# A change to a kernel

A Trainium2 kernel in raw Bass. Each change is traced through the code before it is run; then its result is given, and at the end why.

## The inputs

The reference program's inputs, by name, type and shape:

~~~text
x: float32 [8, 128, 128]
ctx_1024: float32 [8, 77, 128]
mask_1x1xSxS2_bk1: bool [1, 1, 128, 77]
L0_attn_ln_gamma: float32 [128]
L0_attn_ln_beta: float32 [128]
L0_attn_w_qkv: float32 [128, 384]
L0_attn_b_qkv: float32 [384]
L0_attn_w_out: float32 [128, 128]
L0_attn_b_out: float32 [128]
L0_xattn_Wq: float32 [128, 128]
L0_xattn_Wkv: float32 [128, 256]
L0_xattn_Wp: float32 [128, 128]
L0_xattn_bp: float32 [128]
L0_xattn_ln_g: float32 [8]
L0_xattn_ln_b: float32 [8]
L0_ffn_gate_w: float32 [8, 128]
L0_ffn_down_w: float32 [8, 64, 128]
L0_ffn_down_b: float32 [8, 64]
L0_ffn_up_w: float32 [8, 128, 64]
L0_ffn_up_b: float32 [8, 128]
L1_attn_ln_w: float32 [128]
L1_attn_ln_b: float32 [128]
L1_attn_r_w1: float32 [128, 64]
L1_attn_r_b1: float32 [64]
L1_attn_r_w2: float32 [64, 1]
L1_attn_r_b2: float32 [1]
L1_attn_Wq: float32 [128, 128]
L1_attn_bq: float32 [128]
L1_attn_Wk: float32 [128, 128]
L1_attn_bk: float32 [128]
L1_attn_Wv: float32 [128, 128]
L1_attn_bv: float32 [128]
L1_attn_Wo: float32 [128, 128]
L1_attn_bo: float32 [128]
L1_attn_in_w: float32 [128, 512]
L1_attn_conv_w: float32 [256, 4]
L1_attn_conv_b: float32 [256]
L1_attn_xproj_w: float32 [256, 40]
L1_attn_dt_w: float32 [8, 256]
L1_attn_dt_b: float32 [256]
L1_attn_A_log: float32 [256, 16]
L1_attn_Dp: float32 [256]
L1_attn_out_w: float32 [256, 128]
L1_xattn_W_q: float32 [128, 128]
L1_xattn_W_k: float32 [128, 128]
L1_xattn_W_v: float32 [128, 128]
L1_xattn_W_o: float32 [128, 128]
L1_ffn_gate_w: float32 [128, 8]
L1_ffn_Wg: float32 [8, 128, 256]
L1_ffn_Wu: float32 [8, 128, 256]
L1_ffn_Wd: float32 [8, 256, 128]
~~~

## The kernel

This version passes the check below. Parts that the changes do not touch are left out, as marked.

~~~python
from contextlib import ExitStack
import math
import numpy as np
import concourse.bass as bass
from concourse import mybir
F32 = mybir.dt.float32
BF16 = mybir.dt.bfloat16
U8 = mybir.dt.uint8
ALU = mybir.AluOpType
ACT = mybir.ActivationFunctionType
AX = mybir.AxisListType
B, T, D = 8, 128, 128
H, HD = 16, 8
G = 4
J = H // G
NU = B * G
NC = 77
# ... lines 18 to 27 left out
EPS = 1e-5
MASKED = -1e30
K_PARTS = [(0, 32), (32, 64), (64, 96)] + [(n, n + 8) for n in range(96, B * H, 8)]
class Ring:
    def __init__(self, banks, full, copied, jobs):
        self.banks, self.full, self.copied, self.jobs = banks, full, copied, jobs
        self.index = {name: n for n, name in enumerate(jobs)}
# ... lines 35 to 48 left out
    def wait_copied(self, eng, *names):
        eng.wait_ge(self.copied, max(self.index[n] for n in names) + 1)
# ... lines 51 to 53 left out
class Count:
    def __init__(self, sem):
        self.sem, self.n = sem, 0
    def then(self, ins):
# ... lines 58 to 65 stand in the diff
        self.Wo, self.XB, self.Xout, self.masked = Wo, XB, Xout, masked
        self.scores_ready = sem(f"{name}_scores_ready")
        self.max_ready = sem(f"{name}_max_ready")
        self.part_ready = sem(f"{name}_part_ready")
        self.flipped_ready = sem(f"{name}_flipped_ready")
        self.flipped_copied = sem(f"{name}_flipped_copied")
        self.shifted_ready = sem(f"{name}_shifted_ready")
        self.exp_ready = sem(f"{name}_exp_ready")
# ... lines 74 to 78 left out
        self.proj_ready = sem(f"{name}_proj_ready")
        self.residual_ready = sem(f"{name}_residual_ready")
        self.stats_ready = sem(f"{name}_stats_ready")
        self.var_ready = sem(f"{name}_var_ready")
        self.eps_ready = sem(f"{name}_eps_ready")
# ... lines 84 to 97 stand in the diff
            + ["xnT.0", "xnT.1", "router.0", "router.1", "srow.0", "srow.1", "W5T", "xprojT", "Wdt.0", "Wdt.1", "k5.0", "k5.1", "v5.0", "v5.1", "xpT.0", "xpT.1"]
            + ["qa", "ka", "permT.0", "permT.1"] + [f"conv.{h}.{c}" for h in range(2) for c in range(2)]
            + [f"delta.{h}.{c}" for h in range(2) for c in range(2)] + [f"z.{h}.{c}" for h in range(2) for c in range(2)]
# ... lines 101 to 108 left out
def _build(nc, ctx, a, out):
    def sb(name, shape, dt=F32):
        return ctx.enter_context(nc.sbuf_tensor(name, shape, dt))
    def sem(name):
        return ctx.enter_context(nc.semaphore(name))
    PS = ctx.enter_context(nc.psum_tensor("PS", [128, 8, 512], F32))
    ident = sb("ident", [128, 128])
    identb = sb("identb", [128, 128], BF16)
    before = sb("before", [128, 128])
    after = sb("after", [128, 128])
    colnum = sb("colnum", [128, 128])
    slot_base = sb("slot_base", [128, 1])
    groupmask = sb("groupmask", [128, G])
    headmask = sb("headmask", [128, J])
    spread8 = sb("spread8", [E0, E0 * BN])
    BT = sb("BT", [128, NH * B * TS // 256, DS])
    earlier = sb("earlier", [8, 8, 8])
# ... lines 126 to 134 left out
    gbpick = sb("gbpick", [128, 2, HD])
    gb2 = sb("gb2", [128, 2])
    ctxN = sb("ctxN", [128, B, D])
    untransposed = sb("untransposed", [128, 12 * D])
    W5 = untransposed[:, 0:4 * D].rearrange("p (i n) -> p i n", i=4)
    W5T = sb("W5T", [128, 4, D])
    mask8 = sb("mask8", [128, NC], U8); maskneg = sb("maskneg", [128, NC], BF16)
    maskf = sb("maskf", [128, NC]); nmasked = sb("nmasked", [128, 1]); anykey = sb("anykey", [128, 1])
    gate3 = sb("gate3", [E0, D]); gate3T = sb("gate3T", [128, E0])
    down3 = untransposed[:, 4 * D:8 * D].rearrange("p (i n) -> p i n", i=4)
    down3T = sb("down3T", [128, 4 * 128]); downb3 = sb("downb3", [128, 4])
    up3 = untransposed[:, 8 * D:12 * D].rearrange("p (e c) -> p e c", e=E0)
    up3T = sb("up3T", [128, 4, D]); upb3 = sb("upb3", [128, D])
# ... lines 148 to 159 left out
    X = [sb(f"X{i}", [128, B, D]) for i in range(2)]
    XH = sb("XH", [128, B, D])
    XB = sb("XB", [128, B, D])
    xT = sb("xT", [128, B, T])
    ctxT = sb("ctxT", [128, B, NC])
    qT = sb("qT", [128, B, T])
    big = sb("big", [128, J * B * T + B * H * VW])
    kM1 = big[:, 0:J * B * T].rearrange("p (j b t) -> p j b t", j=J, b=B)
    V1 = big[:, J * B * T:].rearrange("p (b h w) -> p b h w", b=B, h=H)
    kM2 = sb("kM2", [128, J, B, NC]); V2full = sb("V2", [128, B * H * VW]); V2 = V2full[0:NC].rearrange("p (b h w) -> p b h w", b=B, h=H)
    kM5 = sb("kM5", [128, J, B, NC]); V5 = sb("V5", [NC, B, H, VW])
    mb1 = sb("mb1", [128, J]); sc2 = sb("sc2", [128, J]); sh2 = sb("sh2", [128, J]); mb4 = sb("mb4", [128, J])
# ... lines 172 to 176 left out
    PT = att[:].rearrange("p (i g j t) -> p i g j t", i=2, g=G, j=J)
    mxp = sb("mxp", [128, 3, G, 32]); negsel = sb("negsel", [128, J, T], BF16); selc = sb("selc", [128, J])
    flipped = sb("flipped", [128, 2, 2 * T])
    outT = sb("outT", [128, G, 128]); rs = sb("rs", [128, 2, H]); oN = sb("oN", [128, 2, D])
    R = sb("R", [128, B, D]); st = sb("st", [128, B, 6]); mv = sb("mv", [128, B, 2]); ve = sb("ve", [128, B]); rstd = sb("rstd", [128, B])
# ... lines 182 to 195 left out
    at1 = Attention(sem, "at1", T, 1 / math.sqrt(HD), kM1, V1, Wo1[:], XB, X[1])
    at2 = Attention(sem, "at2", NC, math.sqrt(HD), kM2, V2, Wp2[:], XB, X[0])
    at5 = Attention(sem, "at5", NC, 1 / math.sqrt(HD), kM5, V5, W5T[:, 3, :], X[0], X[1], masked=True)
    def upper(t):
        a = t[:].bitcast(BF16)
        if len(t.shape) == 4:
            return a.rearrange("p a b (n k) -> p a b n k", k=2)[:, :, :, :, 1]
        return a.rearrange("p a (n k) -> p a n k", k=2)[:, :, :, 1]
    def bank4(i, p=128):
        return PS[0:p, i, :].rearrange("p (b t) -> p b t", b=4)
# ... lines 206 to 208 left out
    def row(ap, p=128):
        return ap.rearrange("(o n) -> o n", o=1).to_broadcast([p, ap.shape[0]])
    loads = {
# ... lines 212 to 218 left out
        "ctx": [(ctxN[0:NC], a["ctx_1024"].rearrange("b t d -> t b d"))],
        "kv2": [(Wkv2[:], a["L0_xattn_Wkv"])],
        "l2": [(Wq2[:], a["L0_xattn_Wq"]), (Wp2[:], a["L0_xattn_Wp"]),
               (bp2[:], row(a["L0_xattn_bp"]))]
              + [(gbrow2[:, c, :], row(a[n])) for c, n in enumerate(("L0_xattn_ln_g", "L0_xattn_ln_b"))],
        "l5": [(W5[:, i, :], a[f"L1_xattn_W_{n}"]) for i, n in enumerate("qkvo")]
              + [(mask8[:], a["mask_1x1xSxS2_bk1"].bitcast(U8).rearrange("(q k) -> q k", k=NC))],
        "l3": [(gate3[:], a["L0_ffn_gate_w"]),
               (down3, a["L0_ffn_down_w"].rearrange("(t e) c d -> (e c) t d", e=2)),
               (downb3[:], a["L0_ffn_down_b"].rearrange("(t e) c -> (e c) t", e=2)),
               (up3, a["L0_ffn_up_w"].rearrange("e d c -> d e c")), (upb3[0:E0], a["L0_ffn_up_b"])],
        "l4": [(lnwb4[:, 0:1], col(a["L1_attn_ln_w"])), (lnwb4[:, 1:2], col(a["L1_attn_ln_b"])),
               (rw1[:], a["L1_attn_r_w1"]), (rb1[:], col(a["L1_attn_r_b1"])), (rw2[:], a["L1_attn_r_w2"]),
# ... lines 232 to 234 left out
              + [(Wqkvo4[:, i, :], a[f"L1_attn_W{n}"]) for i, n in enumerate("qkvo")],
        "bc4": [(posbias[TS:T, :], row(a["L1_attn_bo"], KSEL))],
        "ssm": [(inw4[:], a["L1_attn_in_w"]),
                (convw[:], a["L1_attn_conv_w"].rearrange("(o n) c -> o n c", o=1).to_broadcast([128, DIN, DC])),
# ... lines 239 to 250 left out
    def load(eng, *keys):
        for k in keys:
            for dst, src in loads[k]:
                eng.dma_start(dst, src, allow_slow_non_contiguous=True).then_inc(ld[k], 16)
# ... lines 255 to 267 left out
    qTflat = qT[:].rearrange("p b t -> p (b t)")
# ... lines 269 to 311 left out
    def _(sp):
# ... lines 313 to 318 left out
        for s in range(DS):
            if s >= NCS:
                sp.wait_ge(event("hC_ready"), NH * (s - NCS + 1))
            sp.dma_start(Csb[s % NCS], Cdram[s:s + 1, :].to_broadcast([128, W768])).then_inc(event(f"C{s % NCS}_loaded"), 16)
        sp.wait_ge(dring.full, dring.index["dl.1"] + 1)
# ... lines 324 to 332 left out
    def _(pool):
        P_ = nc.gpsimd
        def step(ins):
            pool.wait_ge(pool_step.sem, pool_step.then(ins))
        def affine(t, op, pattern, multiplier=1):
            return P_.affine_select(out=t, in_=t, compare_op=op, fill=1.0, base=0, pattern=pattern,
                                    channel_multiplier=multiplier)
        P_.memset(ident[:], 0.0)
        P_.memset(neg_half[:], -0.5)
        P_.memset(half_bh[:], -0.5)
        P_.memset(upb3[:], 0.0).then_inc(event("upb_zero"), 1)
        step(P_.memset(eps_col[:], EPS))
        affine(ident[:], ALU.not_equal, [[-1, 128]]).then_inc(const_ready, 1)
        pool.wait_ge(const_ready, 1)
        P_.memset(identb[:], 0.0)
        P_.memset(before[:], 0.0)
        P_.memset(after[:], 0.0)
        P_.memset(earlier[:], 0.0)
        P_.memset(mxp[:], 0.0).then_inc(event("mxp_zero"), 1)
        step(P_.memset(spread8[:], 1.0))
        affine(identb[:], ALU.not_equal, [[-1, 128]])
        affine(before[:], ALU.is_ge, [[1, 128]], -1)
        affine(after[:], ALU.is_ge, [[-1, 128]])
        affine(earlier[:], ALU.is_ge, [[-1, 8], [1, 8]], 0)
        def value_ones(*values):
            for v in values:
                ins = P_.memset(v[:, :, :, HD:VW], 0.0)
            step(ins)
            for v in values:
                ins = P_.memset(v[:, :, :, HD:HD + 1], 1.0)
            ins.then_inc(event("v_ones"), 1)
        powers = Count(ln_rstd)
        def rstds():
            for c in range(2):
                pool.wait_ge(ln_var, powers.n + 1)
                h = slice(c * HB, (c + 1) * HB)
                powers.then(P_.tensor_tensor(out=rstd[:, h], in0=ve[:, h], in1=neg_half[:], op=ALU.pow))
        def attention_pool(at, later=None):
            for b in range(B):
                pool.wait_ge(at.eps_ready, b + 1)
                P_.tensor_tensor(out=rstd[:, b:b + 1], in0=ve[:, b:b + 1], in1=neg_half[:, 0:1], op=ALU.pow)\
# ... lines 374 to 376 left out
        def wide(bias):
            return bias[:].rearrange("p (o n) -> p o n", o=1).to_broadcast([128, B, D])
        rstds()
        P_.iota(colnum[:], pattern=[[1, 128]], base=0, channel_multiplier=0, allow_small_or_imprecise_dtypes=True)
        P_.iota(slot_base[:], pattern=[[0, 1]], base=TS, channel_multiplier=1, allow_small_or_imprecise_dtypes=True)
        P_.memset(xpT[:, :, 0:DC - 1], 0.0)
        P_.memset(cT[:], 0.0)
        P_.tensor_tensor(out=spread8[:].rearrange("p (e c) -> p e c", e=E0), in0=spread8[:].rearrange("p (e c) -> p e c", e=E0),
                         in1=ident[0:E0, 0:E0].rearrange("p (e o) -> p e o", o=1).to_broadcast([E0, E0, BN]), op=ALU.mult)
        value_ones(V1)
        value_ones(V2)
        def key_squares():
            dring.wait_copied(pool, "kv.3")
            P_.tensor_tensor(out=sq[0:NC], in0=qc[0:NC], in1=qc[0:NC], op=ALU.mult).then_inc(event("k_sq"), 1)
# ... lines 391 to 398 left out
        def residual1():
            loaded(pool, "x0", "x1", "a1")
            step(P_.tensor_tensor(out=XB[:], in0=X[0][:], in1=X[0][:], op=ALU.add))
            P_.tensor_tensor(out=XB[:], in0=XB[:], in1=wide(bo1), op=ALU.add).then_inc(at1.xb_ready, 1)
        def residual2():
            loaded(pool, "l2")
            P_.tensor_tensor(out=XB[:], in0=X[1][:], in1=wide(bp2), op=ALU.add).then_inc(at2.xb_ready, 1)
# ... lines 406 to 411 left out
        pool.wait_ge(aring.full, aring.index["k2.1"] + 1)
        P_.tensor_tensor(out=sq[:, 0:HB], in0=qc[:, 0:HB], in1=qc[:, 0:HB], op=ALU.mult).then_inc(event("q_sq"), 1)
# ... lines 414 to 420 left out
        for c in range(2):
            h = slice(c * HB, (c + 1) * HB)
            pool.wait_ge(event("ve4_ready"), c + 1)
            P_.tensor_tensor(out=rstd4[:, h], in0=ve4[:, h], in1=neg_half[:], op=ALU.pow).then_inc(event("rstd4_ready"), 1)
        for c in range(2):
            h = slice(c * HB, (c + 1) * HB)
            P_.tensor_tensor(out=rstd[:, h], in0=ve[:, h], in1=neg_half[:], op=ALU.pow).then_inc(event("rstd3_ready"), 1)
        pool.wait_ge(event("equal_scores"), 1)
        P_.tensor_tensor(out=eq, in0=eq, in1=before[:].rearrange("p (o t) -> p o t", o=1).to_broadcast([128, B, T]),
                         op=ALU.mult).then_inc(event("equal_earlier"), 1)
# ... lines 431 to 433 left out
        P_.tensor_tensor(out=qGa, in0=qTa.rearrange("p (o b) k -> p o b k", o=1).to_broadcast([128, G, B, KSEL]),
                         in1=groupmask[:].rearrange("p (g o q) -> p g o q", o=1, q=1).to_broadcast([128, G, B, KSEL]),
                         op=ALU.mult).then_inc(event("qa_copies"), 1)
        aring.wait_copied(pool, "conv.1.1")
        for h in range(NH):
            P_.tensor_scalar(out=xD[:, h * W768:(h + 1) * W768], in0=xc[:, h, :], scalar1=Dp[:, h:h + 1], scalar2=None,
                             op0=ALU.mult).then_inc(event("xD_ready"), 1)
        for n in range(NH * DS - 1):
# ... lines 442 to 446 left out
            P_.tensor_tensor(out=hC[n % NHC], in0=hst[n % NHS], in1=Csb[s % NCS], op=ALU.mult)\
# ... lines 448 to 452 left out
    def _(act):
        A_ = nc.scalar.activation
        def step(ins):
            act.wait_ge(act_step.sem, act_step.then(ins))
        def copy_out(name, dst, view, func=ACT.Identity, **kw):
            A_(dst, view(aring.take(act, name)), func, **kw).then_inc(aring.copied, 1)
        def masked(name, dst, view, scale, shift):
            i = aring.take(act, name)
            for j in range(J):
                ins = A_(dst(j), view(i), ACT.Identity, scale=scale[:, j:j + 1],
# ... lines 463 to 466 left out
        def bank_ctx(i):
            return PS[:, i, 0:HB * NC].rearrange("p (b n) -> p b n", b=HB)
        def half(t, c):
            return t[:, c * HB:(c + 1) * HB, :]
        def attention_scalar(at, between):
            nk = at.nk
            def exponentials(i, groups):
                if i >= 2:
# ... lines 475 to 481 stand in the diff
                    exponentials(i, (0, 1))
                if 0 <= i - 1 < B:
                    act.wait_ge(at.pv_done, i)
# ... lines 485 to 496 stand in the diff
        def table(func):
            k = next(tables)
            A_(table_out[:, k:k + 1], eps_col[:], func)
# ... lines 500 to 503 left out
        for c in range(2):
            copy_out(f"x0T.{c}", half(xT, c), bank4, scale=gamma1[:], bias=beta1[:])
        loaded(act, "a1")
        act.wait_ge(event("small1"), 1)
        for c in range(2):
            copy_out(f"q1.{c}", half(qT, c), bank4, bias=bqk1[:, 0:1])
            if c == 0:
                masked("k1.0", lambda j: kM1[:, j, 0:HB, :], bank4, headmask, mb1)
        table(ACT.Exp)
        def x1_half():
            copy_out("x1T.0", half(xT, 0), bank4)
            copy_out("down3T", down3T[:], bank_full)
        def mixture_weights():
            copy_out("up3T", up3T[:], bank4)
            copy_out("gate3T", gate3T[:], lambda i: PS[:, i, 0:E0])
        attention_scalar(at1, {B: x1_half, B + 1: mixture_weights})
        copy_out("x1T.1", half(xT, 1), bank4)
        act.wait_ge(event("small2"), 1)
        def key2_copies(c):
            masked(f"k2.{c}", lambda j: kM2[:, j, c * HB:(c + 1) * HB, :], bank_ctx, sc2, sh2)
# ... lines 524 to 526 left out
        A_(hr0[:], hss[:], ACT.Sqrt, scale=1.0 / HD, bias=eps_col[:]).then_inc(event("q_std"), 1)
        table(ACT.Exp)
        key2_copies(1)
        for c in range(2):
            copy_out(f"q2T.{c}", half(qT, c), bank4, scale=gb2[:, 0:1], bias=gb2[:, 1:2])
        attention_scalar(at2, {B: lambda: copy_out("x2T.0", half(xT, 0), bank4)})
        dring.wait_copied(act, "logits8")
        A_(g8[:], g8[:], ACT.Exp).then_inc(event("gate3_exp"), 1)
# ... lines 535 to 566 left out
        A_(Pa, Pa, ACT.Exp, scale=1 / math.sqrt(HD)).then_inc(event("pa_exp"), 1)
        loaded(act, "ssm")
        A_(Aneg[:], Alog[:], ACT.Exp).then_inc(event("a_exp"), 1)
# ... lines 570 to 572 left out
        for h in range(NH):
            for c in range(2):
# ... lines 575 to 577 left out
                A_(sp_relu[:, h, w], PS[:, i, 0:W384], ACT.Relu, bias=dtb[:, h:h + 1]).then_inc(aring.copied, 1)
            act.wait_ge(aring.copied, aring.emptied)
            A_(sp_exp[:, h, :], sp_abs[:, h, :], ACT.Exp, scale=-1.0).then_inc(event("sp_exp"), 1)
        for h in range(NH):
            act.wait_ge(event("sp_exp"), h + 1)
            A_(sp_log[:, h, :], sp_exp[:, h, :], ACT.Ln, bias=1.0).then_inc(event("sp_log"), 1)
# ... lines 584 to 587 left out
        def decay(n):
# ... lines 589 to 593 left out
            A_(dA[n % NDA].rearrange("p (b t) -> p b t", b=B)[:, :, 1:TS],
               delta[:, h, :].rearrange("p (b t) -> p b t", b=B)[:, :, 1:TS],
               ACT.Exp, scale=Aneg[:, h, s:s + 1]).then_inc(event("dA_ready"), 1)
        def scale(s):
# ... lines 598 to 621 left out
        A_(zs[:], zs[:], ACT.Silu).then_inc(event("z_ready"), 1)
# ... lines 623 to 627 left out
        for k in range(E1 * NI * 2):
            if k == NI * 2:
                dring.wait_copied(act, "logits6")
                A_(aff[:], aff[:], ACT.Exp).then_inc(event("aff_exp"), 1)
# ... lines 632 to 634 left out
            A_(silu6[k % 4], PS[:, k % 2, :], ACT.Silu).then_inc(event("silu_ready"), 1)
    @block.vector
    def _(dve):
        V_ = nc.vector
        def step(ins):
            dve.wait_ge(dve_step.sem, dve_step.then(ins))
# ... lines 641 to 647 left out
        def norm_stats(src, c):
            for b in range(c * HB, (c + 1) * HB):
                ins = V_.bn_stats(st[:, b, :], src[:, b, :])
            step(ins)
            for b in range(c * HB, (c + 1) * HB):
                ins = V_.bn_aggr(mv[:, b, :], st[:, b, :])
            step(ins)
            var_sent.then(V_.tensor_scalar(ve[:, c * HB:(c + 1) * HB], mv[:, c * HB:(c + 1) * HB, 1], EPS, None, ALU.add))
        def norm_apply(src, dst, done, c):
            norm_apply.taken += 1
            dve.wait_ge(ln_rstd, norm_apply.taken)
            for b in range(c * HB, (c + 1) * HB):
                ins = V_.tensor_scalar(dst[:, b, :], src[:, b, :], mv[:, b, 0:1], rstd[:, b:b + 1],
                                       ALU.subtract, ALU.mult)
            ins.then_inc(event(done), 1)
        norm_apply.taken = 0
        def centre(W, k):
            w = W.rearrange("p (h d) -> p h d", h=H)
            step(V_.tensor_reduce(wmean[:, k, :], w, axis=AX.X, op=ALU.add))
            step(V_.tensor_scalar(wmean[:, k, :], wmean[:, k, :], 1.0 / HD, None, ALU.mult))
            return V_.tensor_tensor(w, w, wmean[:, k, :].rearrange("p (h o) -> p h o", o=1).to_broadcast([128, H, HD]),
                                    ALU.subtract)
        def head_sums(rows, squares, sums):
            dve.wait_ge(event(squares), 1)
            V_.tensor_reduce(hss[0:rows], sq[0:rows].rearrange("p b (h d) -> p (b h) d", d=HD), axis=AX.X,
                             op=ALU.add).then_inc(event(sums), 1)
            dve.wait_ge(event(sums), 1)
            V_.tensor_scalar(hvar[0:rows], hss[0:rows], 1.0 / HD, EPS, ALU.mult, ALU.add).then_inc(event(sums), 1)
            dve.wait_ge(event(sums), 2)
        def head_scale(rows, rstds, done):
            V_.tensor_tensor(sq[0:rows].rearrange("p b (h d) -> p (b h) d", d=HD),
                             qc[0:rows].rearrange("p b (h d) -> p (b h) d", d=HD),
                             rstds[0:rows].rearrange("p (n o) -> p n o", o=1).to_broadcast([rows, B * H, HD]),
                             ALU.mult).then_inc(event(done), 1)
        def attention_vector(at, between):
            nk = at.nk
            def maximum(b, g):
                dve.wait_ge(at.scores_ready, G * b + g + 1)
# ... lines 686 to 692 stand in the diff
                    dve.wait_ge(at.max_ready, G * (b + 1))
                else:
                    dve.wait_ge(at.part_ready, 2 * b + 1)
                whole = mxp[:, b % 3, :, J * k:J * (k + 1)]
                V_.tensor_tensor(mxp[:, b % 3, :, J * (k + 1):J * (k + 2)], whole, upper(mxp)[:, b % 3, :, J * k:J * (k + 1)],
# ... lines 698 to 712 stand in the diff
                        dve.wait_ge(at.normed, n - 1)
                    ins = V_.reciprocal(rs[:, n % 2, :].rearrange("p (h o) -> p h o", o=1), o[:, :, HD:HD + 1])
                    if at.masked:
# ... lines 716 to 724 stand in the diff
                        dve.wait_ge(at.flipped_ready, n + 2)
                    V_.tensor_tensor(oN[:, n % 2, :].rearrange("p (h d) -> p h d", h=H), o[:, :, 0:HD],
                                     rs[:, n % 2, :].rearrange("p (h o) -> p h o", o=1).to_broadcast([128, H, HD]),
# ... lines 728 to 753 stand in the diff
            return v.rearrange("p (b o) -> p b o", o=1).to_broadcast(shape)
        dve.wait_ge(const_ready, 1)
        dve.wait_ge(event("mxp_zero"), 1)
        step(V_.tensor_reduce(headmask[:], ident[:].rearrange("p (g j d) -> p j g d", g=G, j=J), axis=AX.XY, op=ALU.add))
        V_.tensor_reduce(groupmask[:], ident[:].rearrange("p (g c) -> p g c", g=G), axis=AX.X, op=ALU.add)\
            .then_inc(event("groupmask"), 1)
        step(V_.tensor_reduce(selc[:], ident[:].rearrange("p (g n j) -> p j g n", g=G, j=J)[:, :, :, 0:3], axis=AX.XY, op=ALU.add))
        V_.tensor_scalar(negsel[:], selc[:].rearrange("p (j o) -> p j o", o=1).to_broadcast([128, J, T]), -1.0, None,
                         ALU.mult).then_inc(event("negsel"), 1)
# ... lines 763 to 772 left out
        for p in range(4):
            kv = PS[0:NC, take(f"kv.{p}"), :].rearrange("p (b n) -> p b n", b=2)
            V_.tensor_copy(qc[0:NC, 2 * p:2 * p + 2, :], kv[:, :, 0:D])
            V_.tensor_copy(V2[:, 2 * p:2 * p + 2, :, 0:HD], kv[:, :, D:2 * D].rearrange("p b (h d) -> p b h d", h=H))\
                .then_inc(dring.copied, 1)
        for c in range(2):
            if c:
                i = take("k1.1")
                for j in range(J):
                    ins = V_.tensor_scalar(kM1[:, j, HB:B, :], bank4(i), headmask[:, j:j + 1], mb1[:, j:j + 1],
# ... lines 783 to 785 left out
            V_.tensor_tensor(V1[:, c * HB:(c + 1) * HB, :, 0:HD],
                             bank4(i).rearrange("p b (h d) -> p b h d", h=H),
                             bv1[:].rearrange("p (o h d) -> p o h d", o=1, h=H).to_broadcast([128, HB, H, HD]),
                             ALU.add).then_inc(dring.copied, 1)
        def weights2():
            loaded(dve, "l2")
            centre(Wq2[:], 1).then_inc(event("w2_centred"), 1)
            step(V_.tensor_reduce(dmask[:], ident[:].rearrange("p (h d) -> p d h", d=HD), axis=AX.X, op=ALU.add))
            step(V_.tensor_tensor(gbpick[:], gbrow2[:], dmask[:].rearrange("p (o d) -> p o d", o=1).to_broadcast([128, 2, HD]),
                                  ALU.mult))
            step(V_.tensor_reduce(gb2[:], gbpick[:], axis=AX.X, op=ALU.add))
            V_.tensor_scalar(sc2[:], headmask[:], gb2[:, 0:1], None, ALU.mult)
            V_.tensor_scalar(sh2[:], headmask[:], gb2[:, 1:2], None, ALU.mult).then_inc(event("small2"), 1)
        def weights5():
            loaded(dve, "l5")
            V_.tensor_scalar(maskneg[:], mask8[:], MASKED, None, ALU.mult)
            step(V_.tensor_reduce(nmasked[:], mask8[:], axis=AX.X, op=ALU.add))
            step(V_.tensor_scalar(anykey[:], nmasked[:], float(NC), None, ALU.is_lt))
        def key_variances():
            head_sums(NC, "k_sq", "k_ss")
        attention_vector(at1, {-1: key_variances, 2: weights2, 3: weights5})
        dve.wait_ge(event("k_rstd"), len(K_PARTS))
        head_scale(NC, hr1, "kn_ready")
        dve.wait_ge(event("kn_ready"), 1)
        for c in range(2):
            V_.tensor_copy(half(qc, c), bank4(take(f"q2.{c}"))).then_inc(dring.copied, 1)
        dring.wait_copied(dve, "q2.1")
        dve.wait_ge(aring.full, aring.index["k2.1"] + 1)
# ... lines 814 to 823 left out
        for c in range(2):
            if c:
                V_.tensor_copy(half(xT, 1), bank4(take("x2T.1"))).then_inc(dring.copied, 1)
# ... lines 827 to 829 left out
            V_.tensor_reduce(pooledT[:, c * HB:(c + 1) * HB], half(xT, c), axis=AX.X, op=ALU.add)\
                .then_inc(event("pooled"), 1)
        i = take("logits8")
        step(V_.tensor_reduce(m8[:], PS[0:8, i, 0:8], axis=AX.X, op=ALU.max))
        V_.tensor_scalar(g8[:], PS[0:8, i, 0:8], m8[:], 1.0 / T, ALU.subtract, ALU.mult).then_inc(dring.copied, 1)
        dve.wait_ge(event("gate3_exp"), 1)
        step(V_.tensor_reduce(m8[:], g8[:], axis=AX.X, op=ALU.add))
        step(V_.reciprocal(m8[:], m8[:]))
        step(V_.tensor_scalar(g8[:], g8[:], m8[:], None, ALU.mult))
        other = g8[:].rearrange("p (o f) -> p o f", o=1).to_broadcast([8, 8, 8])
        own = g8[:].rearrange("p (e o) -> p e o", o=1).to_broadcast([8, 8, 8])
# ... lines 841 to 860 left out
        for c in range(2):
            h = slice(c * HB, (c + 1) * HB)
            V_.tensor_tensor(half(R, c), half(X[0], c), bank4(take(f"up.{c}")), ALU.add).then_inc(dring.copied, 1)
# ... lines 864 to 871 left out
            V_.scalar_tensor_tensor(ve4[:, h], ve[:, h], EPS, mv[:, h, 1], ALU.mult, ALU.add).then_inc(event("ve4_ready"), 1)
# ... lines 873 to 981 left out
        for c in range(2):
            i = take(f"dl.{c}")
            V_.scalar_tensor_tensor(half(R, c), half(X[1], c), 2.0, bank4(i), ALU.mult, ALU.add).then_inc(dring.copied, 1)
# ... lines 985 to 990 left out
        V_.tensor_copy(half(xT, 1), bank4(take("x5T.1"))).then_inc(dring.copied, 1)
        dve.wait_ge(at5.x_ready, B)
        for e in range(E1 + 1):
# ... lines 994 to 1013 left out
            if e >= 1:
                p = e - 1
                for c in range(2):
# ... lines 1017 to 1024 left out
                    if p == E1 - 1:
                        dve.wait_ge(event("summed"), B * p + HB * (c + 1))
                        norm_stats(R, c)
        for c in range(2):
            norm_apply(R, X[0], "out_ready", c)
    @block.tensor
    def _(pe):
        M_ = nc.tensor.matmul
# ... lines 1033 to 1038 left out
        def keep_busy(bank, n):
            for _ in range(n):
                M_(PS[:, bank, :], identb[:], negsel[:].rearrange("p j t -> p (j t)"), start=True, stop=True)
        def transposes(name, srcs, rows, cols, ring=aring, ready=None, idle=0):
# ... lines 1043 to 1046 left out
            for k, src in enumerate(srcs):
                ins = nc.tensor.transpose(PS[0:cols, i, k * rows:(k + 1) * rows], src, ident[0:rows, 0:rows])
            ins.then_inc(ring.full, 1)
        def product(ring, name, lhsT, rhs, rows=128, cols=512):
            i = fill(ring, name)
            M_(PS[0:rows, i, 0:cols], lhsT, rhs, start=True, stop=True).then_inc(ring.full, 1)
        def row_products(ring, name, lhsTs, rhs, rows=128, width=D):
            i = fill(ring, name)
            for k, lhsT in enumerate(lhsTs):
                ins = M_(PS[0:rows, i, k * width:(k + 1) * width], lhsT, rhs, start=True, stop=True)
# ... lines 1057 to 1061 left out
            for c in range(2):
                transposed_half(stage, c, X_, ready, per_half, idle=0 if c else idle)
        def attention_tensor(at, between, idle):
            nk = at.nk
# ... lines 1066 to 1097 stand in the diff
                for g in range(G):
                    pe.wait_ge(at.exp_ready, G * b + g + 1)
                    for j in range(J):
                        ins = M_(PS[32 * j:32 * j + 32, 6, 128 * g:128 * g + 128], at.V[0:nk, b, J * g + j, :],
# ... lines 1102 to 1116 stand in the diff
            aring.drain(pe)
            scores(0)
            dring.drain(pe)
# ... lines 1120 to 1122 left out
            flips(-1)
            keep_busy(6, 4)
            for i in range(B + 4):
                if i < B:
                    shifted(i)
                if i == 0:
# ... lines 1129 to 1145 stand in the diff
                        ins = nc.tensor.transpose(PS[:, 6, 128 * g:128 * g + 128], outT[:, g, :], ident[:])
                    ins.then_inc(at.out_ready, 1)
                if i in between:
                    pe.wait_ge(at.exp_ready, G * B)
                    between[i]()
            pe.wait_ge(at.residual_ready, B)
        pe.wait_ge(const_ready, 1)
        loaded(pe, "ctx")
        for c in range(2):
            transposes(f"ctxT.{c}", [ctxN[0:NC, b, :] for b in range(c * HB, (c + 1) * HB)], NC, 128)
        aring.wait_copied(pe, "ctxT.1")
        pe.wait_ge(event("w2_centred"), 1)
        for p in range(4):
            row_products(dring, f"kv.{p}", [ctxT[:, b, :] for b in (2 * p, 2 * p + 1)], Wkv2[:], NC, 2 * D)
# ... lines 1160 to 1176 left out
        pe.wait_ge(event("negsel"), 1)
# ... lines 1178 to 1206 left out
        nc.tensor.transpose(PS[0:8, i, 0:8], c8[:], ident[0:8, 0:8]).then_inc(dring.full, 1)
# ... lines 1208 to 1213 left out
        for c in range(2):
            pe.wait_ge(event("hid_scaled"), 4 * (c + 1))
            i = fill(dring, f"up.{c}")
            for b4 in range(HB):
                b = c * HB + b4
                dst = PS[:, i, b4 * D:(b4 + 1) * D]
# ... lines 1220 to 1252 left out
        M_(PS[:, i, 0:B], after[:], unsel[:], start=True, stop=True).then_inc(dring.full, 1)
# ... lines 1254 to 1466 left out
~~~

## The check

Each version is built for the chip and then run in the instruction-level simulator with its race detector on. The run must end, and the outputs must be finite and agree with the reference within bounds. A version can fail by a data race, a semaphore race, a deadlock, NaN or inf, wrong values, a read of memory that it has not written, or a refusal by the build. The simulator fills memory that was never written with NaN and refuses most reads of bytes that still belong to an earlier tile.

## Change 1, to the kernel above

~~~diff
--- before.py
+++ after.py
@@ -58,8 +58,12 @@
         ins.then_inc(self.sem, 1)
         self.n += 1
         return self.n
-SCORE_BANKS = 6
-BURSTS = [burst for i in range(-2, B) for burst in ([("exp", i)] if i >= 0 else []) + ([("max", i + 2)] if i + 2 < B else [])]
+RING_BANKS = [0, 1, 2, 3, 4, 5, 7]
+BURSTS = [("max", 0), ("flip", -1), ("max", 1)]
+for _i in range(B):
+    BURSTS += [("exp", _i), ("flip", _i)] + ([("max", _i + 2)] if _i + 2 < B else [])
+SLOTS = [(what, i, g) for what, i in BURSTS for g in range(1 if what == "flip" else G)]
+PLACE = {slot: n for n, slot in enumerate(SLOTS)}
 class Attention:
     def __init__(self, sem, name, nk, scale, kM, V, Wo, XB, Xout, masked=False):
         self.nk, self.scale, self.kM, self.V = nk, scale, kM, V
@@ -84,14 +88,26 @@
         self.rstd_ready = sem(f"{name}_rstd_ready")
         self.x_ready = sem(f"{name}_x_ready")
         self.xb_ready = sem(f"{name}_xb_ready")
-    def bank(self, burst, g):
-        return (4 * BURSTS.index(burst) + g) % SCORE_BANKS
-    def wait_banks(self, pe, burst):
-        for g in range(G):
-            place = 4 * BURSTS.index(burst) + g - SCORE_BANKS
-            if place >= 0:
-                what, b = BURSTS[place // G]
-                pe.wait_ge(self.max_ready if what == "max" else self.exp_ready, G * b + place % G + 1)
+    def bank(self, what, i, g=0):
+        if what == "flip" and i >= B:
+            return 7
+        return RING_BANKS[PLACE[what, i, g] % len(RING_BANKS)]
+    def wait_flip_read(self, pe, i):
+        pe.wait_ge(self.flipped_copied, i + 2)
+        if i >= 3:
+            pe.wait_ge(self.residual_ready, i - 2)
+    def wait_bank(self, pe, what, i, g=0):
+        if what == "flip" and i >= B:
+            pe.wait_ge(self.exp_ready, G * B)
+            self.wait_flip_read(pe, i - 1)
+            return
+        place = PLACE[what, i, g] - len(RING_BANKS)
+        if place >= 0:
+            before, k, slot = SLOTS[place]
+            if before == "flip":
+                self.wait_flip_read(pe, k)
+            else:
+                pe.wait_ge(self.max_ready if before == "max" else self.exp_ready, G * k + slot + 1)
 ACT_JOBS = (["ctxT.0", "ctxT.1", "x0T.0", "x0T.1", "q1.0", "k1.0", "q1.1"]
             + ["x1T.0", "down3T", "up3T", "gate3T", "x1T.1", "k2.0", "k2.1", "q2T.0", "q2T.1"]
             + ["x2T.0"] + [f"hid.{t}.{c}" for c in range(2) for t in range(4)]
@@ -475,7 +491,7 @@
                     act.wait_ge(at.pv_done, i - 1)
                 for g in groups:
                     act.wait_ge(at.shifted_ready, G * i + g + 1)
-                    A_(PT[0:nk, i % 2, g], bank4(at.bank(("exp", i), g), nk), ACT.Exp, scale=at.scale)\
+                    A_(PT[0:nk, i % 2, g], bank4(at.bank("exp", i, g), nk), ACT.Exp, scale=at.scale)\
                         .then_inc(at.exp_ready, 1)
             for i in range(-1, B + 4):
                 if 0 <= i < B:
@@ -485,12 +501,12 @@
                     if i >= 2:
                         act.wait_ge(at.out_ready, i - 1)
                     A_(outT[:], bank4(6), ACT.Copy).then_inc(at.outT_copied, 1)
-                if 0 <= i < B:
-                    exponentials(i, (2, 3))
                 if i < B + 2:
                     lo, hi = (0 if i + 1 < B else T), (2 * T if i >= 2 else T)
                     act.wait_ge(at.flipped_ready, i + 2)
-                    A_(flipped[:, i % 2, lo:hi], PS[:, 7, lo:hi], ACT.Copy).then_inc(at.flipped_copied, 1)
+                    A_(flipped[:, i % 2, lo:hi], PS[:, at.bank("flip", i), lo:hi], ACT.Copy).then_inc(at.flipped_copied, 1)
+                if 0 <= i < B:
+                    exponentials(i, (2, 3))
                 if i in between:
                     between[i]()
         tables = iter(range(8))
@@ -686,7 +702,7 @@
                 if b >= 3:
                     dve.wait_ge(at.flipped_ready, b - 2)
                 V_.tensor_reduce(mxp[:, b % 3, g, 0:J],
-                                 PS[:, at.bank(("max", b), g), 0:J * nk].rearrange("p (j k) -> p j k", j=J),
+                                 PS[:, at.bank("max", b, g), 0:J * nk].rearrange("p (j k) -> p j k", j=J),
                                  axis=AX.X, op=ALU.max).then_inc(at.max_ready, 1)
             def remainder(b, k):
                 if k == 0:
@@ -698,15 +714,18 @@
                                  ALU.subtract).then_inc(at.part_ready, 1)
             o = PS[:, 6, :].rearrange("p (h w) -> p h w", h=H)
             for i in range(-2, B + 4):
-                ahead, done, left = i + 2 < B, 0 <= i - 1 < B, 0 <= i - 4 < B
+                ahead, done, added, left = i + 2 < B, 0 <= i - 1 < B, 0 <= i - 3 < B, 0 <= i - 4 < B
                 b, n, r = i - 4, i - 1, i - 3
+                if added:
+                    dve.wait_ge(at.proj_ready, r + 1)
+                    if i < B + 2:
+                        dve.wait_ge(at.flipped_copied, i + 2)
+                    if r == 0 and not at.masked:
+                        dve.wait_ge(at.xb_ready, 1)
+                    V_.tensor_tensor(R[:, r, :], at.XB[:, r, :], PS[:, at.bank("flip", i), 2 * T:3 * T], ALU.add)\
+                        .then_inc(at.residual_ready, 1)
                 if ahead:
                     maximum(i + 2, 0)
-                if left:
-                    dve.wait_ge(at.residual_ready, b + 1)
-                    V_.bn_stats(st[:, b, :], R[:, b, :]).then_inc(at.stats_ready, 1)
-                if ahead:
-                    maximum(i + 2, 1)
                 if done:
                     dve.wait_ge(at.out_ready, n + 1)
                     if n >= 2:
@@ -716,9 +735,8 @@
                         step(ins)
                         ins = V_.tensor_scalar(rs[:, n % 2, :], rs[:, n % 2, :], anykey[:], None, ALU.mult)
                     ins.then_inc(at.recip_ready, 1)
-                if left:
-                    dve.wait_ge(at.stats_ready, b + 1)
-                    V_.bn_aggr(mv[:, b, :], st[:, b, :]).then_inc(at.var_ready, 1)
+                if ahead:
+                    maximum(i + 2, 1)
                 if done:
                     dve.wait_ge(at.recip_ready, n + 1)
                     if n >= 2:
@@ -728,26 +746,21 @@
                                      ALU.mult).then_inc(at.normed, 1)
                 if ahead:
                     maximum(i + 2, 2)
-                if left:
-                    dve.wait_ge(at.var_ready, b + 1)
-                    V_.tensor_scalar(ve[:, b:b + 1], mv[:, b, 1:2], EPS, None, ALU.add).then_inc(at.eps_ready, 1)
-                if ahead:
                     maximum(i + 2, 3)
                     remainder(i + 2, 0)
-                if 0 <= r < B:
-                    dve.wait_ge(at.proj_ready, r + 1)
-                    if i < B + 2:
-                        dve.wait_ge(at.flipped_copied, i + 2)
-                    if r == 0 and not at.masked:
-                        dve.wait_ge(at.xb_ready, 1)
-                    V_.tensor_tensor(R[:, r, :], at.XB[:, r, :], PS[:, 7, 2 * T:3 * T], ALU.add)\
-                        .then_inc(at.residual_ready, 1)
-                if ahead:
-                    remainder(i + 2, 1)
                 if left:
                     dve.wait_ge(at.rstd_ready, b + 1)
                     V_.tensor_scalar(at.Xout[:, b, :], R[:, b, :], mv[:, b, 0:1], rstd[:, b:b + 1],
                                      ALU.subtract, ALU.mult).then_inc(at.x_ready, 1)
+                if ahead:
+                    remainder(i + 2, 1)
+                if added:
+                    dve.wait_ge(at.residual_ready, r + 1)
+                    V_.bn_stats(st[:, r, :], R[:, r, :]).then_inc(at.stats_ready, 1)
+                    dve.wait_ge(at.stats_ready, r + 1)
+                    V_.bn_aggr(mv[:, r, :], st[:, r, :]).then_inc(at.var_ready, 1)
+                    dve.wait_ge(at.var_ready, r + 1)
+                    V_.tensor_scalar(ve[:, r:r + 1], mv[:, r, 1:2], EPS, None, ALU.add).then_inc(at.eps_ready, 1)
                 if i in between:
                     between[i]()
         def wide(v, shape):
@@ -1066,32 +1079,42 @@
             def rows(g):
                 return slice(32 * g, 32 * g + 32)
             def scores(b):
-                at.wait_banks(pe, ("max", b))
                 for g in range(G):
-                    dst = PS[:, at.bank(("max", b), g), 0:J * nk].rearrange("p (j k) -> p j k", j=J)
-                    if at.masked:
-                        M_(dst, identb[:], maskneg[:].rearrange("p (o k) -> p o k", o=1).to_broadcast([128, J, nk]),
-                           start=True, stop=False)
+                    at.wait_bank(pe, "max", b, g)
+                if at.masked:
+                    for k in range(G):
+                        for t in range(G):
+                            g = (t + k) % G
+                            M_(PS[:, at.bank("max", b, g), 0:J * nk].rearrange("p (j k) -> p j k", j=J), identb[rows(t), :],
+                               maskneg[rows(t), :].rearrange("p (o k) -> p o k", o=1).to_broadcast([32, J, nk]),
+                               start=(k == 0), stop=False)
                 for g in range(G):
-                    dst = PS[:, at.bank(("max", b), g), 0:J * nk].rearrange("p (j k) -> p j k", j=J)
+                    dst = PS[:, at.bank("max", b, g), 0:J * nk].rearrange("p (j k) -> p j k", j=J)
                     M_(dst, qT[rows(g), b, :], at.kM[rows(g), :, b, :], start=not at.masked, stop=True)\
                         .then_inc(at.scores_ready, 1)
             def shifted(b):
-                at.wait_banks(pe, ("exp", b))
+                for g in range(G):
+                    at.wait_bank(pe, "exp", b, g)
                 pe.wait_ge(at.flipped_copied, b + 1)
-                if at.masked:
-                    for g in range(G):
-                        M_(PS[0:nk, at.bank(("exp", b), g), :].rearrange("p (j t) -> p j t", j=J), maskneg[:],
-                           identb[:].rearrange("p (o t) -> p o t", o=1).to_broadcast([128, J, T]), start=True, stop=False)
                 for j in range(J):
                     for g in range(G):
-                        M_(PS[0:nk, at.bank(("exp", b), g), j * T:(j + 1) * T], at.kM[rows(g), j, b, :], qT[rows(g), b, :],
-                           start=not at.masked, stop=False)
+                        M_(PS[0:nk, at.bank("exp", b, g), j * T:(j + 1) * T], at.kM[rows(g), j, b, :], qT[rows(g), b, :],
+                           start=True, stop=False)
                     for g in range(G):
-                        ins = M_(PS[0:nk, at.bank(("exp", b), g), j * T:(j + 1) * T], negsel[rows(g), j, 0:nk],
-                                 upper(flipped)[rows(g), (b - 1) % 2, 0:T], start=False, stop=not at.masked or j == J - 1)
-                        if j == J - 1:
+                        ins = M_(PS[0:nk, at.bank("exp", b, g), j * T:(j + 1) * T], negsel[rows(g), j, 0:nk],
+                                 upper(flipped)[rows(g), (b - 1) % 2, 0:T], start=False, stop=not at.masked)
+                        if j == J - 1 and not at.masked:
                             ins.then_inc(at.shifted_ready, 1)
+                if at.masked:
+                    for k in range(G):
+                        for t in range(G):
+                            g = (t + k) % G
+                            q = slice(32 * t, 32 * t + 32)
+                            ins = M_(PS[0:nk, at.bank("exp", b, g), :].rearrange("p (j t) -> p j t", j=J)[:, :, q], maskneg[q, :],
+                                     identb[q, q].rearrange("p (o t) -> p o t", o=1).to_broadcast([32, J, 32]),
+                                     start=False, stop=(k == G - 1))
+                            if k == G - 1:
+                                ins.then_inc(at.shifted_ready, 1)
             def weigh(b):
                 if b:
                     pe.wait_ge(at.normed, b)
@@ -1102,15 +1125,21 @@
                                  PT[0:nk, b % 2, g, j, :], start=True, stop=True)
                 ins.then_inc(at.pv_done, 1)
             def flips(i):
-                if i >= 0:
-                    pe.wait_ge(at.flipped_copied, i + 1)
+                at.wait_bank(pe, "flip", i)
+                bank = at.bank("flip", i)
+                if 0 <= i - 3 < B:
+                    r = i - 3
+                    pe.wait_ge(at.flipped_copied, r + 4)
+                    M_(PS[:, bank, 2 * T:3 * T], flipped[:, (r + 2) % 2, T:2 * T], at.Wo, start=True, stop=True)\
+                        .then_inc(at.proj_ready, 1)
                 if i + 1 < B:
                     pe.wait_ge(at.part_ready, 2 * (i + 2))
-                    ins = nc.tensor.transpose(PS[:, 7, 0:T], mxp[:, (i + 1) % 3].rearrange("p g c -> p (g c)"), ident[:])
-                if i >= 2:
+                    ins = nc.tensor.transpose(PS[:, bank, 0:T], mxp[:, (i + 1) % 3].rearrange("p g c -> p (g c)"), ident[:])
+                if 0 <= i - 2 < B:
                     pe.wait_ge(at.normed, i - 1)
-                    ins = nc.tensor.transpose(PS[:, 7, T:2 * T], oN[:, (i - 2) % 2, :], ident[:])
-                ins.then_inc(at.flipped_ready, 1)
+                    ins = nc.tensor.transpose(PS[:, bank, T:2 * T], oN[:, (i - 2) % 2, :], ident[:])
+                if i < B + 2:
+                    ins.then_inc(at.flipped_ready, 1)
             if idle:
                 dring.drain(pe)
                 keep_busy(6, idle)
@@ -1129,17 +1158,10 @@
                     keep_busy(6, 4)
                 if 0 <= i - 1 < B:
                     weigh(i - 1)
+                if i < B + 3:
+                    flips(i)
                 if i + 2 < B:
                     scores(i + 2)
-                if 0 <= i - 3 < B:
-                    r = i - 3
-                    pe.wait_ge(at.flipped_copied, r + 4)
-                    if r:
-                        pe.wait_ge(at.residual_ready, r)
-                    M_(PS[:, 7, 2 * T:3 * T], flipped[:, (r + 2) % 2, T:2 * T], at.Wo, start=True, stop=True)\
-                        .then_inc(at.proj_ready, 1)
-                if i < B + 2:
-                    flips(i)
                 if 0 <= i - 1 < B:
                     pe.wait_ge(at.outT_copied, i)
                     for g in range(G):
~~~

### Trace

1. The hunks in order.
   - Header: `SCORE_BANKS = 6` becomes seven `RING_BANKS`; flips join the burst list, with `SLOTS` and `PLACE`.
   - Class: new `bank`, `wait_flip_read` and `wait_bank`.
   - ACT: new bank names; the `flipped` copy now precedes `exponentials(i, (2, 3))`.
   - DVE: the residual add moves to the top of a trip, statistics and eps to its end.
   - PE `scores`: the mask becomes 32-row pieces.
   - PE `shifted`: the mask moves after the scores, in 32-row, 32-column pieces, and the `shifted_ready` increments move there when masked.
   - PE `flips`: absorbs the projection; `flips(i)` now comes before `scores(i + 2)`.

2. Ring places. max0 is 0..3 (banks 0,1,2,3), flip-1 is 4 (bank 4), and max1 is 5..8 (banks 5,7,0,1). For i=0..5, exp_i is 9+9i..12+9i, flip_i is 13+9i and max_{i+2} starts at 14+9i. The tail is exp6 63..66, flip6 67, exp7 68..71 and flip7 72. Lines 1120 to 1122 are left out, so the place of `scores(1)` beside `flips(-1)` is unseen; places 4 and 5..8 use different banks from each other, and place 4 needs no wait, so either order keeps the banks apart.

3. Does each wait cover the previous occupant? exp0 looks back to places 2,3,4,5: `max_ready` 3 and 4, `flipped_copied` 1, `max_ready` 5. flip0 looks to place 6, `max_ready` 6. In a middle trip, exp3 (36..39) looks to 29..32: exp2 g2, exp2 g3, flip2, max4 g0. flip2 has no projection, and `wait_flip_read` asks for a residual only from i=3, so this agrees. exp7 looks to 61..64: max7 g2 and g3, exp6 g0 and g1. flip7 looks to 65, exp6 g2. The previous occupant is covered each time.

4. Flips 8, 9 and 10 use bank 7. Its last ring user is place 69, exp7 g1, covered by `exp_ready` 32. The previous flip is covered by `flipped_copied` 9, 10 and 11; the ACT copy runs for i=-1..9, giving 11 at most. For flip 10, `flipped_ready` is not incremented and no copy waits for it; DVE waits for `proj_ready` 8 alone, and only the projection was written there. No count is short.

5. Could the residual at the top of the DVE trip deadlock? DVE trip i waits for `proj_ready` i-2 and `flipped_copied` i+2. PE `flips(i)` needs `part_ready` 2(i+2), from remainder(i+1) in DVE trip i-1, and `normed` i-1, also from trip i-1. ACT reaches copy i after `pv_done` i, which needs `weigh(i - 1)`, ahead of `flips(i)`. `scores(i + 2)` needs exp_i g0 and g1, which ACT issues before the copy. `rstd_ready` b+1 in trip i needs eps of r=i-4, issued at the end of trip i-1. Every edge points back, so no cycle appears in the printed lines.

6. Does `flipped[:, i % 2]` survive its readers? Copy i waits for `flipped_ready` i+2, issued on PE after `shifted(i)` and after the projection of `flips(i - 1)`. The old half was read by `shifted(i - 1)` and that projection. The Trainium skill's TensorE page says matmuls complete in program order, which closes this.

7. ACT and DVE both read the flip bank, and a clash would be a PSUM collision. DVE waits for `flipped_copied` i+2 while `i < B + 2`, so the reads are serial.

8. Masked `scores`. k=0 starts banks g=t over the full `J * nk` width; k=1..3 accumulate other row pieces, and the score product has `start=not at.masked`, False. The four pieces sum to the identity product. After that, `scores_ready` rises in order g=0,1,2,3, matching `G * b + g + 1`. Values and counts hold.

9. Masked `shifted`, written bits. For each j the first matmul has `start=True`. Unmasked, slice j is complete before j+1 clears the bank's bits, so nothing is lost. Masked, j=3 clears the bits of columns 0..383 in the quadrants of nk=77, and the mask matmuls follow with `start=False`. Do they add? The skill's PSUM page says a matmul without the first flag overwrites where the bit is clear, and the first flag clears the whole 2 KiB bank. Each bank receives each column group q exactly once (g=0: t=0,3,2,1 for k=0..3), so slices j=0,1,2 hold only the mask term and lose their scores. Slice j=3 is right. On the chip that gives finite wrong weights in `at5`.

10. Masked `shifted_ready` order. At k=3 the loop runs t=0,1,2,3 with `g = (t + k) % G`, so g=3,0,1,2. The increments follow `if k == G - 1`, so they complete banks 3,0,1,2. ACT waits `act.wait_ge(at.shifted_ready, G * i + g + 1)` with g=0,1,2,3. For i=0, g=0 passes at value 1, which marks bank 3 of the group. The last mask matmul of exp group 0 (t=1, columns 32..63 of each j) carries the second increment.

11. Is that read ordered otherwise? The exp g=0 read takes the whole of `bank4(at.bank("exp", i, g), nk)`, place 9, ring bank 2, including columns 32..63. At i=0 no `pv_done` wait intervenes, and nothing else on ACT waits for that PE matmul. Value 1 can be met while the t=1 matmul is still writing. g=1 passes at 2 with its own matmul carrying increment 3, and g=2 passes at 3 with its matmul carrying 4. Only g=3 is safe. The increments all come from one in-order PE stream, so this is a data race on a PSUM bank, not a semaphore race.

12. Remaining places. Row pieces starting at 0, 32, 64 and 96 are legal tile starts, and `identb[q, q]` and `maskneg[q, :]` are both BF16 on matching partitions. Mask matmuls from different row tiles reach one bank a few instructions apart, for instance bank g=1 at (k=0,t=1) then (k=1,t=0). The PSUM page warns that different row tiles must not meet in one bank, so that is a further collision risk, in `scores` too. The statistics chain in DVE waits for each of its own steps.

13. Weighing. Attention 1 and 2 are unmasked and trace clean. In `at5` two faults are certain from the code: ACT reads exp groups 0 to 2 one increment early, and on the chip the cleared bits make three of four slices lose their scores. The unordered access is met during the run, at the first exponential of `at5`. The forecast is a data race on PSUM, with wrong values behind it.

Verdict before the run: it fails with a data race (chance of passing: 3 in 100).

### Result

The version failed with a data race.

~~~text
PsumBankConflict: PSUM bank conflict (core 0): PE WRITE(PS) and the earlier PE WRITE(PS) both use PSUM bank 1, partitions 0-31, and nothing orders them: the earlier instruction is PE instruction #1706 and engine PE is only synchronized with PE instructions through #1699. PSUM collision: two Tensor Engine matmuls from different row tiles (stationary operands at SBUF partitions 32 and 0, tiling mode 32x128) write the same PSUM bank quadrant (partitions 0-127 and 0-127) without ordering. The PE array runs different row tiles of one tiling mode concurrently; on trn2 this is NRT error 1004 (PSUM_COLLISION) at 4 or more fp32 columns per matmul and silently wrong sums at 1-2 columns.
Prior Instruction I-5075 :  PE Matmult out=[dt.float32@PS_set+512:[[4096, 128], [1, 308]]] in=[dt.bfloat16@maskneg_set+2464:[[77, 32], [0, 4], [1, 77]], dt.bfloat16@identb_set+4096:[[128, 32], [1, 128]]] start_tensor_calc=True stop_tensor_calc=False tile_size=(32, 128) tile_position=(32, 0) 
Current Instruction I-5078 :  PE Matmult out=[dt.float32@PS_set+512:[[4096, 128], [1, 308]]] in=[dt.bfloat16@maskneg_set:[[77, 32], [0, 4], [1, 77]], dt.bfloat16@identb_set:[[128, 32], [1, 128]]] start_tensor_calc=False stop_tensor_calc=False tile_size=(32, 128) tile_position=(0, 0) 
~~~

## Trying a fix

Step 12 found this: in masked `scores`, `scores_ready` aside, bank 1 takes (k=0,t=1), instruction I-5075 at row tile 32, then (k=1,t=0), I-5078 at row tile 0. PE is synchronized only through #1699, short of #1706. `shifted` repeats the slip, beside steps 9 and 10; whole 128-row mask products, issued first, cure all three.

~~~diff
--- before.py
+++ after.py
@@ -1083,10 +1083,8 @@
                     at.wait_bank(pe, "max", b, g)
                 if at.masked:
-                    for k in range(G):
-                        for t in range(G):
-                            g = (t + k) % G
-                            M_(PS[:, at.bank("max", b, g), 0:J * nk].rearrange("p (j k) -> p j k", j=J), identb[rows(t), :],
-                               maskneg[rows(t), :].rearrange("p (o k) -> p o k", o=1).to_broadcast([32, J, nk]),
-                               start=(k == 0), stop=False)
+                    for g in range(G):
+                        M_(PS[:, at.bank("max", b, g), 0:J * nk].rearrange("p (j k) -> p j k", j=J), identb[:],
+                           maskneg[:].rearrange("p (o k) -> p o k", o=1).to_broadcast([128, J, nk]),
+                           start=True, stop=False)
                 for g in range(G):
                     dst = PS[:, at.bank("max", b, g), 0:J * nk].rearrange("p (j k) -> p j k", j=J)
@@ -1097,23 +1095,17 @@
                     at.wait_bank(pe, "exp", b, g)
                 pe.wait_ge(at.flipped_copied, b + 1)
+                if at.masked:
+                    for g in range(G):
+                        M_(PS[0:nk, at.bank("exp", b, g), :].rearrange("p (j t) -> p j t", j=J), maskneg[:],
+                           identb[:].rearrange("p (o t) -> p o t", o=1).to_broadcast([128, J, T]), start=True, stop=False)
                 for j in range(J):
                     for g in range(G):
                         M_(PS[0:nk, at.bank("exp", b, g), j * T:(j + 1) * T], at.kM[rows(g), j, b, :], qT[rows(g), b, :],
-                           start=True, stop=False)
+                           start=not at.masked, stop=False)
                     for g in range(G):
                         ins = M_(PS[0:nk, at.bank("exp", b, g), j * T:(j + 1) * T], negsel[rows(g), j, 0:nk],
-                                 upper(flipped)[rows(g), (b - 1) % 2, 0:T], start=False, stop=not at.masked)
-                        if j == J - 1 and not at.masked:
+                                 upper(flipped)[rows(g), (b - 1) % 2, 0:T], start=False, stop=not at.masked or j == J - 1)
+                        if j == J - 1:
                             ins.then_inc(at.shifted_ready, 1)
-                if at.masked:
-                    for k in range(G):
-                        for t in range(G):
-                            g = (t + k) % G
-                            q = slice(32 * t, 32 * t + 32)
-                            ins = M_(PS[0:nk, at.bank("exp", b, g), :].rearrange("p (j t) -> p j t", j=J)[:, :, q], maskneg[q, :],
-                                     identb[q, q].rearrange("p (o t) -> p o t", o=1).to_broadcast([32, J, 32]),
-                                     start=False, stop=(k == G - 1))
-                            if k == G - 1:
-                                ins.then_inc(at.shifted_ready, 1)
             def weigh(b):
                 if b:
~~~

Each bank now gets one 128-row mask product and then products from row tile g alone, so no two row tiles of one tiling mode meet there. The mask's `start=True` sets the written bits before the scores add, and `shifted_ready` rises as g=0,1,2,3. The seven-bank ring, the merged flips and the moved statistics stay. Their counts traced clean through attention 1 and 2; the remaining risk is a fault in the tail of `at5` or after it that this message hid. Chance of passing: 91 in 100.

The patched version passed the check.

The run confirms that the patched version clears the row-tile conflict and everything after it in the check; it was not run on a chip. The patch cures the fault. It gives up the 32-row mask pieces in both places and the late mask in `shifted`. A single 128-row mask after the scores, with `start` only at j=0, might keep that order, untested. No run tested the `shifted` hunks alone.

## Why change 1 failed

The deciding rule is on the Trainium skill's PSUM page: different row tiles may not write one bank at the same time, and software must order them. In-order matmul completion does not supply that ordering. Before the change one product with all of `identb[:]` and `maskneg[:]` filled each bank, and only row tile g followed.

The hazard is one of the chip too: the page measured error 1004 for two row tiles of one tiling mode writing one bank and quadrant at four or more fp32 columns, and these products write 308.

The trace in hindsight. The class was right, but it was ranked on a wrong first cause: steps 10 and 11, ACT reading exp groups early. The reported pair appears in step 12, but only as a "further collision risk".

Step 13 is false in "met during the run, at the first exponential of `at5`": the PE conflict comes earlier, in the masks of `scores`, at `max` 0. Step 8 closed "Values and counts hold" without testing the row tiles; the sums are right only if the writes are ordered.

Steps 9 to 11 survive recounting: on the chip slices 0 to 2 lose their scores, and the increments complete groups 3, 0, 1, 2. The failing run reached neither. The patched version has neither: the mask comes first with `start=True`, and the increments follow g. Step 2 set aside the left-out lines soundly.

To carry over. When matmuls use only some rows of the array, as when a full-height product is split into 32-row pieces, list for each PSUM bank and quadrant which row tiles write it. If any two writes from different row tiles of one tiling mode share one with nothing ordering them, treat it as a collision despite in-order completion.
